# A change to a kernel

A Trainium2 kernel in raw Bass. Each change is traced through the code before it is run; then its result is given, and at the end why.

## The inputs

The reference program's inputs, by name, type and shape:

~~~text
x: float32 [32, 64, 256]
ctx_2048: float32 [32, 1601, 256]
itok_BxS_0_1023: int32 [32, 64]
L0_xattn_W_kvc: float32 [256, 64]
L0_xattn_W_dq: float32 [256, 96]
L0_xattn_W_uq: float32 [96, 2048]
L0_xattn_W_qr: float32 [96, 1024]
L0_xattn_W_uk: float32 [64, 2048]
L0_xattn_W_kr: float32 [64, 64]
L0_xattn_W_uv: float32 [64, 2048]
L0_xattn_W_o: float32 [2048, 256]
L0_attn_W_in: float32 [1160, 256]
L0_attn_conv_w: float32 [640, 4]
L0_attn_conv_b: float32 [640]
L0_attn_dt_bias: float32 [8]
L0_attn_A_log: float32 [8]
L0_attn_D: float32 [8]
L0_attn_norm_w: float32 [512]
L0_attn_W_out: float32 [256, 512]
L0_ffn_wg: float32 [32, 256]
L0_ffn_w1: float32 [32, 256, 96]
L0_ffn_v1: float32 [32, 256, 96]
L0_ffn_w2: float32 [32, 96, 256]
~~~

## The kernel

This version passes the check below. Parts that the changes do not touch are left out, as marked.

~~~python
from contextlib import ExitStack
import numpy as np
import concourse.bass as bass
from concourse import mybir
ALU = mybir.AluOpType
ACT = mybir.ActivationFunctionType
F32 = mybir.dt.float32
BF16 = mybir.dt.bfloat16
I32 = mybir.dt.int32
AX_X = mybir.AxisListType.X
P = 128
B, L, D = 32, 64, 256
NB = P // L
T = B * L // P
DC = D // P
KEYS = 128
ALL_KEYS = 1601
NKC = -(-ALL_KEYS // KEYS)
LAST = ALL_KEYS - (NKC - 1) * KEYS
LOOKBACK = 8
H, HD = 16, 128
KVC, QC, R = 64, 96, 64
NP_ = H // 2
DI, NH, PH, NS, TAPS = 512, 8, 64, 64, 4
XC = DI // P
CH = XC + 2
E, K8, F = 32, 8, 96
EG = 4
GW = EG * F
G = E // EG
GC = GW // P
NEG = -1e30
SCALE = float(1.0 / np.sqrt(np.float32(HD + R)))
LN_EPS = 1e-5
CONSTS = [("ident", P), ("same_l", P), ("later", P), ("upto", L), ("upto4", L), ("key_no", KEYS),
          ("cos_q", R), ("sin_q", R), ("cos_k", R), ("sin_k", R), ("half", 1),
          ("one", 1)]
PARAMS = [("dt_bias", NH), ("a_log", NH), ("d_skip", DI), ("norm_w", XC), ("conv_w", CH * TAPS), ("conv_b", CH)]
def columns(fields):
    at, out = 0, {}
    for name, width in fields:
        out[name] = (at, at + width)
        at += width
    return out, at
# ... lines 45 to 48 left out
    def put(name, values):
        out[:, c[name][0]:c[name][1]] = values
    def rope(pos):
        half = R // 2
        inv = (1.0 / np.float32(10000.0) ** (np.arange(half, dtype=np.float32) / half)).astype(np.float32)
        ang = pos.astype(np.float32)[:, None] * inv
        cos, sin = np.cos(ang), np.sin(ang)
        return np.concatenate([cos, cos], 1), np.concatenate([-sin, sin], 1)
# ... lines 57 to 73 left out
ORDER = ["kv", "trb", "trm", "bc", "qc", "xp", "lg", "kt", "gu0", "qup0", "conv0", "z", "qup1", "conv1", "gu1",
# ... lines 75 to 78 left out
def build(nc, xt, ctxT, seg, consts, key_tables, key_row, params, w_dq, w_qr, w_uqT, w_ukT, w_kvc, w_kvcT, w_kr, w_uvT, w_o,
# ... lines 80 to 82 left out
    with ExitStack() as ctx:
        def sb(name, shape, dt=F32):
            return ctx.enter_context(nc.sbuf_tensor(name, shape, dt))
        def sem(name):
            return ctx.enter_context(nc.semaphore(name))
# ... lines 88 to 104 left out
        def const(name):
            return c_sb[:, cc[name][0]:cc[name][1]]
        def param(name):
            return p_sb[:, pc[name][0]:pc[name][1]]
# ... lines 109 to 138 left out
        oT = sb("oT", [P, NP_, NB, L])
# ... lines 140 to 172 left out
        wide_k = q_sb
# ... lines 174 to 183 left out
        seg_out = sb("seg_out", [P, 2])
# ... lines 185 to 191 left out
        ps = ctx.enter_context(nc.psum_tensor("ps", [P, 4, 512], F32))
        ps_g = ctx.enter_context(nc.psum_tensor("ps_g", [P, 512], F32))
        ps_u = ctx.enter_context(nc.psum_tensor("ps_u", [P, 512], F32))
        ps_t = ctx.enter_context(nc.psum_tensor("ps_t", [P, 512], F32))
        ps_y = ctx.enter_context(nc.psum_tensor("ps_y", [P, 512], F32))
# ... lines 197 to 233 left out
        pt_copied = sem("pT_copied")
        pv_done = sem("pv_done")
        o_copied = sem("oT_copied")
# ... lines 237 to 283 left out
        gsilu_done = sem("gate_silu_done")
        gu_prod = sem("gate_up_product")
        h_done = sem("h_done")
        ht_done = sem("hT_done")
        ht_copied = sem("hT_copied")
        down_done = sem("down_done")
        x3_ready = sem("x3_ready")
        passed = sem("waits_passed")
        seg_fold = sem("seg_distance")
        seg_step = sem("seg_range_steps")
        flag_sum = sem("wide_flag_summed")
        flag_ready = sem("wide_flag_ready")
        w_enter = sem("wide_entered")
        w_leave = sem("wide_left")
        w_row = sem("wide_key_row_loaded")
        w_mask = sem("wide_mask_steps")
        w_loaded = sem("wide_ctx_loaded")
        w_kdone = sem("wide_keys_done")
        w_klat = sem("wide_latent_copied")
        w_kpart = sem("wide_rot_parts")
        w_krot = sem("wide_keys_rotated")
        w_kturn = sem("wide_keys_transposed")
        w_kT = sem("wide_kT_copied")
        w_q = sem("wide_q_copied")
        w_score = sem("wide_scores_done")
        w_max = sem("wide_max_done")
# ... lines 310 to 314 left out
        w_pv = sem("wide_pv_done")
        w_attn = sem("wide_o_copied")
        SOFT, GATE = 12, 7
        def reuse(eng, s, value):
            if not (isinstance(value, int) and value <= 0):
                eng.wait_ge(s, value)
        def stand_alone(eng):
            eng.sem_inc(passed, 1)
        class Steps:
            def __init__(self, eng, s, tile, per):
                self.eng, self.s, self.base, self.per, self.k = eng, s, tile * per, per, 0
            def link(self, ins):
                self.k += 1
                assert self.k <= self.per
                ins.then_inc(self.s, 1)
                self.eng.wait_ge(self.s, self.base + self.k)
        def turns(eng, run):
            run(0, True, False, False)
            run(1, True, True, False)
            run(2, True, True, True)
            with eng.Fori(3, T - 1) as n:
                run(n, True, True, True)
            run(T - 1, True, True, True)
            run(T, False, True, True)
            run(T + 1, False, False, True)
        def run_order(steps, n, attn, scan, moe):
            for name in ORDER:
                chain, fn = steps.get(name, (None, None))
                if fn is None:
                    continue
                if chain == "a" and attn:
                    fn(n)
                if chain == "s" and scan:
                    fn(n - 1)
                if chain == "m" and moe:
                    fn(n - 2)
                if chain == "next" and not (isinstance(n, int) and n + 1 >= T):
                    fn(n + 1)
        def read_flag(eng):
            eng.wait_ge(flag_ready, 1)
            return eng.value_load(wide_flag[0:1, 0:1], min_val=0, max_val=P)
        def meet(eng, s, t):
            eng.sem_inc(s, 1)
            eng.wait_ge(s, t * 3 + 3)
            stand_alone(eng)
        block = ctx.enter_context(nc.Block())
        @block.sync
        def _(sp):
            sp.dma_start(c_sb[:], consts).then_inc(s_const, 16)
            sp.dma_start(p_sb[:], params).then_inc(s_const, 16)
            sp.dma_start(seg_i[:], seg).then_inc(s_const, 16)
            n_setup = 0
            for dst, src in ((wuqT_st, w_uqT), (wukT_st, w_ukT), (wq_sb[:, :, KVC:KVC + R], w_qr),
                             (wkvcT_sb, w_kvcT), (wkr_sb[:], w_kr), (wk_sb[:, :, 0:KVC], w_kvc),
                             (wuvT_st, w_uvT), (wo_lo, w_o[:, 0:NP_, :]), (wo_hi, w_o[:, NP_:H, :]),
                             (wdq_sb[:], w_dq), (win_sb[:], w_in), (wout_sb[:], w_out), (wg_sb[:], wg)):
                sp.dma_start(dst, src).then_inc(s_wsetup, 16)
                n_setup += 16
            def load(t):
                reuse(sp, ln_out[0], t)
                sp.dma_start(x_in[:], xt[bass.ts(t, P), :]).then_inc(s_x, 16)
                reuse(sp, kv_done, t)
                sp.dma_start(ctx_sb[:].rearrange("p b c k -> p (b c k)"), ctxT[bass.ds(t * NKC * P, P), :])\
                    .then_inc(s_ctx, 16)
                reuse(sp, x1_ready, t)
                sp.dma_start(x_res[:], xt[bass.ts(t, P), :]).then_inc(s_xres, 16)
            def store(t):
                sp.wait_ge(x3_ready, t + 1)
                sp.dma_start(out[bass.ts(t, P), :], x3[:]).then_inc(s_store, 16)
            load(0)
            for dst, src in ((w1_sb, w1), (v1_sb, v1), (w2_sb, w2)):
                sp.dma_start(dst[:].rearrange("p c n -> p (c n)"), src).then_inc(s_wmoe, 16)
            load(1)
            load(2)
            with sp.Fori(2, T - 1) as n:
                load(n + 1)
                store(n - 2)
            store(T - 3)
            store(T - 2)
            store(T - 1)
            sp.wait_ge(s_store, 16 * T)
        @block.tensor
        def _(pe):
            mm = nc.tensor.matmul
            pe.wait_ge(s_const, 48)
            pe.wait_ge(s_wsetup, 16 * 13)
            for hh in range(H):
                ins = mm(ps[0:QC, hh // 8, (hh % 8) * KVC:(hh % 8 + 1) * KVC], wuqT_st[:, hh, :], wukT_st[:, hh, :],
                         start=True, stop=True)
                if hh % 8 == 7:
                    ins.then_inc(s_setup, 1)
            for c in range(DC):
                ins = mm(ps[:, 2, c * R:(c + 1) * R], wkvcT_sb[:, c * P:(c + 1) * P], wkr_sb[:], start=True, stop=True)
            ins.then_inc(s_setup, 1)
            for j in range(NP_):
                if j >= 2:
                    pe.wait_ge(s_setup_ev, 3 + j - 1)
                for e in range(2):
                    hh = 2 * j + e
                    wo = wo_lo if hh < NP_ else wo_hi
                    ins = mm((ps_g if j % 2 else ps_u)[e * KVC:(e + 1) * KVC, 0:D],
                             wuvT_st[:, hh, :], wo[:, hh % NP_, :], start=True, stop=True)
                ins.then_inc(s_setup, 1)
            pe.wait_ge(s_setup_ev, 3 + NP_)
            pe.wait_ge(s_setup_misc, 3)
            pe.wait_ge(seg_step, 2)
            mm(ps_t[0:1, 0:1], seg_out[:, 1:2], const("one"), start=True, stop=True).then_inc(flag_sum, 1)
            flag = read_flag(pe)
            def wide(t):
                with pe.If(flag > 0):
                    meet(pe, w_enter, t)
                    for b in range(NB):
                        u = t * NB + b
                        with pe.Fori(0, NKC) as c:
                            pe.wait_ge(w_loaded, u * NKC * 32 + c * 32 + 32)
                            for d in range(DC):
                                ins = mm(ps[:, 0, 0:P], wide_ctx[:, d, :], wk_sb[:, d, :], start=(d == 0),
                                         stop=(d == DC - 1))
                            ins.then_inc(w_kdone, 1)
                            pe.wait_ge(w_krot, u * NKC + c + 1)
                            nc.tensor.transpose(ps[:, 1, 0:P], wide_stage, ident).then_inc(w_kturn, 1)
                        pe.wait_ge(w_mask, t * 3 + 3)
                        pe.wait_ge(w_kT, u * NKC * 2 + NKC * 2)
                        stand_alone(pe)
                        own = slice(b * L, (b + 1) * L)
                        with pe.Fori(0, NP_) as j:
                            pe.wait_ge(w_q, u * NP_ + j + 1)
                            for q in range(-(-ALL_KEYS // 512)):
                                n = min(512, ALL_KEYS - q * 512)
                                mm(ps[:, q, 0:n], const("same_l")[own, :], wide_mask[own, q * 512:q * 512 + n],
                                   start=True, stop=False)
                                ins = mm(ps[:, q, 0:n], wide_q, wide_kT[:, q * 512:q * 512 + n], start=False, stop=True)
                            ins.then_inc(w_score, 1)
                            pe.wait_ge(w_prob, u * NP_ + j + 1)
                            for c in range(NKC):
                                n = KEYS if c < NKC - 1 else LAST
                                ins = nc.tensor.transpose(ps[0:n, c // 4, c % 4 * P:(c % 4 + 1) * P],
                                                          wide_p[:, c * KEYS:c * KEYS + n], ident)
                            ins.then_inc(w_pturn, 1)
                            pe.wait_ge(w_pT, u * NP_ * 2 + j * 2 + 2)
                            stand_alone(pe)
                            for e in range(2):
                                for c in range(NKC):
                                    n = KEYS if c < NKC - 1 else LAST
                                    ins = mm(ps_g[e * KVC:(e + 1) * KVC, 0:L], wide_k[0:n, c, 0:KVC],
                                             wide_pT[0:n, c, e * L:(e + 1) * L], start=(c == 0), stop=(c == NKC - 1))
                            ins.then_inc(w_pv, 1)
                    meet(pe, w_leave, t)
            def transpose_in(k, t, bank):
                pe.wait_ge(ln_out[k], t + 1)
                for c in range(DC):
                    ins = nc.tensor.transpose(bank[:, c * P:(c + 1) * P], xn[:, k, c * P:(c + 1) * P], ident)
                ins.then_inc(ln_tr[k], 1)
            def kv(t):
                reuse(pe, x1_ready, t)
                pe.wait_ge(s_ctx, (t + 1) * 16)
                for b in range(NB):
                    for c in range(DC):
                        ins = mm(ps[:, 0, b * P:(b + 1) * P], ctx_sb[:, b, c, :], wk_sb[:, c, :],
                                 start=(c == 0), stop=(c == DC - 1))
                ins.then_inc(kv_done, 1)
                transpose_in(0, t, ps[:, 0, D:])
            def qc(t):
                pe.wait_ge(ln_T[0], t + 1)
                for c in range(DC):
                    ins = mm(ps[0:QC, 1, 0:P], wdq_sb[:, c, :], xnT[:, 0, c, :], start=(c == 0), stop=(c == DC - 1))
                ins.then_inc(qc_done, 1)
            def kt(t):
                pe.wait_ge(k_rot, t + 1)
                for b in range(NB):
                    ins = nc.tensor.transpose(ps[:, 0, b * P:(b + 1) * P], k_sb[:, b, :], ident)
                ins.then_inc(kt_done, 1)
            def q_up(pair):
                def run(t):
                    for n in (2 * pair, 2 * pair + 1):
                        if n == 0:
                            pe.wait_ge(qc_copied, t + 1)
                        elif n == 1:
                            pe.wait_ge(kt_copied, t + 1)
                        else:
                            pe.wait_ge(q_parts, t * 12 + 3 * (n - 1))
                        mm(ps[:, 1 - n % 2, :], qcT[:], wq_sb[:, EG * n:EG * n + EG, :], start=True, stop=True)\
                            .then_inc(qup_done, 1)
                return run
            def q_transpose(pair):
                def run(t):
                    for n in (2 * pair, 2 * pair + 1):
                        if pair == 0:
                            pe.wait_ge(q_parts, t * 12 + 3 * (n + 3))
                            pe.wait_ge(q_rot, t * 4 + n + 1)
                        else:
                            pe.wait_ge(qt_copied, t * 4 + n - 1)
                            pe.wait_ge(q_rot, t * 4 + n + 1)
                        for hh in range(4):
                            ins = nc.tensor.transpose(ps[:, 1 - n % 2, hh * P:(hh + 1) * P], q_sb[:, 4 * n + hh, :],
                                                      ident)
                        ins.then_inc(qt_done, 1)
# ... lines 512 to 530 left out
            def p_transpose(b):
                def run(t):
                    if b == 0:
                        pe.wait_ge(exp_done, t * 16 + 16)
                    else:
                        pe.wait_ge(pt_copied, t * 4 + 2)
                    pe.wait_ge(prob_done, t * NB + b + 1)
                    for half in range(2):
                        for j in range(4):
                            ins = nc.tensor.transpose(ps[:, half, j * P:(j + 1) * P], probs[:, b, 4 * half + j, :],
                                                      ident)
                        ins.then_inc(pt_done, 1)
                return run
            def pv(t):
                pe.wait_ge(pt_copied, t * 4 + 4)
                for b in range(NB):
                    for e in range(2):
                        ins = mm(ps[e * KVC:(e + 1) * KVC, b, :], k_sb[:, b, 0:KVC], pT[:, b, e, :, :],
                                 start=True, stop=True)
                    ins.then_inc(pv_done, 1)
            def attn_out(t):
                pe.wait_ge(o_copied, t * NB + NB)
                for j in range(NP_):
                    ins = mm(ps[:, 0, 0:D], oT[:, j, :, :], wvo_sb[:, j, :], start=(j == 0), stop=(j == NP_ - 1))
                ins.then_inc(ao_done, 1)
            def trb(t):
                reuse(pe, yt_copied, t)
                transpose_in(1, t, ps[:, 2, :])
            def bc(t):
                pe.wait_ge(ln_T[1], t + 1)
                reuse(pe, x2_ready, t)
                for c in range(DC):
                    mm(ps[:, 3, 0:NH], xnT[:, 1, c, :], win_sb[:, c, 2 * DI + 2 * NS:2 * DI + 2 * NS + NH],
                       start=(c == 0), stop=(c == DC - 1))
                for m in range(2):
                    at = 2 * DI + m * NS
                    for c in range(DC):
                        ins = mm(ps[0:NS, 3, (m + 1) * P:(m + 2) * P], win_sb[:, c, at:at + NS], xnT[:, 1, c, :],
                                 start=(c == 0), stop=(c == DC - 1))
                ins.then_inc(bc_done, 1)
            def xp(t):
                for m in range(XC):
                    for c in range(DC):
                        ins = mm(ps[:, 2, m * P:(m + 1) * P], win_sb[:, c, DI + m * P:DI + (m + 1) * P],
                                 xnT[:, 1, c, :], start=(c == 0), stop=(c == DC - 1))
                ins.then_inc(xpart_done, 1)
            def z(t):
                pe.wait_ge(dt_raw, t + 1)
                for c in range(DC):
                    ins = mm(ps[:, 3, :], xnT[:, 1, c, :], win_sb[:, c, 0:DI], start=(c == 0), stop=(c == DC - 1))
                ins.then_inc(z_done, 1)
            def decay_(t):
                pe.wait_ge(pad_copied, t * 2 + 2)
                pe.wait_ge(decay_in_done, t + 1)
                mm(ps[:, 2, :], const("later"), decay_in[:], start=True, stop=True).then_inc(decay_sum, 1)
            def xh_(t):
                pe.wait_ge(zsilu_done, t + 1)
# ... lines 588 to 598 left out
            def scan_(t):
                pe.wait_ge(scanw_done, t + 1)
                pe.wait_ge(xhdt_done, t + 1)
                stand_alone(pe)
                for b in range(NB):
                    own = slice(b * L, (b + 1) * L)
                    for hh in range(NH):
                        ins = mm(ps[own, 3, hh * PH:(hh + 1) * PH], scan_w[own, hh, :], xh_dt[own, hh, :],
                                 start=True, stop=True)
                ins.then_inc(y_done, 1)
            def scanT(t):
                pe.wait_ge(yg_done, t + 1)
                for c in range(XC):
                    ins = nc.tensor.transpose(ps[:, 2, c * P:(c + 1) * P], y_gated[:, c * P:(c + 1) * P], ident)
                ins.then_inc(yt_done, 1)
            def scan_out(t):
                pe.wait_ge(yt_copied, t + 1)
                for c in range(XC):
                    ins = mm(ps[:, 3, 0:D], yT[:, c, :], wout_sb[:, c, :], start=(c == 0), stop=(c == XC - 1))
                ins.then_inc(so_done, 1)
            def trm(t):
                if isinstance(t, int) and t == 0:
                    pe.wait_ge(s_wmoe, 48)
                reuse(pe, ht_copied, t * G)
                transpose_in(2, t, ps_t)
            def lg(t):
                pe.wait_ge(ln_T[2], t + 1)
                reuse(pe, gu_prod, t * G)
                for c in range(DC):
                    ins = mm(ps_g[:, 0:E], xnT[:, 2, c, :], wg_sb[:, c, :], start=(c == 0), stop=(c == DC - 1))
                ins.then_inc(lg_done, 1)
            def gate_up(g):
                def run(t):
                    if g == 0:
                        pe.wait_ge(lg_copied, t + 1)
                    else:
                        pe.wait_ge(gu_prod, t * G + g)
                    for w, bank in ((w1_sb, ps_g), (v1_sb, ps_u)):
                        for c in range(DC):
                            ins = mm(bank[:, 0:GW], xnT[:, 2, c, :], w[:, c, g * GW:(g + 1) * GW],
                                     start=(c == 0), stop=(c == DC - 1))
                    ins.then_inc(gu_done, 1)
                return run
            def h_transpose(g):
                def run(t):
                    if g == 0:
                        pe.wait_ge(ln_T[2], t + 1)
                    else:
                        pe.wait_ge(ht_copied, t * G + g)
                    pe.wait_ge(h_done, t * G + g + 1)
                    for c in range(GC):
                        ins = nc.tensor.transpose(ps_t[:, c * P:(c + 1) * P], h[:, g % 2, c * P:(c + 1) * P], ident)
                    ins.then_inc(ht_done, 1)
                return run
            def down(g):
                def run(t):
                    if g == 0:
                        reuse(pe, x3_ready, t)
                    pe.wait_ge(ht_copied, t * G + g + 1)
                    for c in range(GC):
                        ins = mm(ps_y[:, 0:D], hT[:, g % 2, c, :], w2_sb[:, g * GC + c, :],
                                 start=(g == 0 and c == 0), stop=(g == G - 1 and c == GC - 1))
                    ins.then_inc(down_done, 1)
                return run
# ... lines 663 to 668 left out
                          f"pt{i}": ("a", p_transpose(i))}
            for g in range(G):
                steps |= {f"gu{g}": ("m", gate_up(g)), f"tr{g}": ("m", h_transpose(g)), f"dn{g}": ("m", down(g))}
            turns(pe, lambda n, a, s, m: run_order(steps, n, a, s, m))
        @block.scalar
        def _(act):
            fn = nc.scalar.activation
            act.wait_ge(s_const, 48)
            fn(a_neg[:], param("a_log"), ACT.Exp).then_inc(s_aexp, 1)
            flag = read_flag(act)
            def wide(t):
                with act.If(flag > 0):
                    meet(act, w_enter, t)
                    act.dma_start(wide_mask[:, 0:NKC * KEYS], key_row).then_inc(w_row, 16)
                    for b in range(NB):
                        u = t * NB + b
                        with act.Fori(0, NKC) as c:
                            act.dma_start(wide_ctx.rearrange("p c k -> p (c k)"),
                                          ctxT[bass.ds((t * NKC + c) * P, P), b * DC * KEYS:(b + 1) * DC * KEYS])\
                                .then_inc(w_loaded, 16)
                            act.dma_start(wide_table, key_tables[bass.ts(c, KEYS), :]).then_inc(w_loaded, 16)
                            act.wait_ge(w_kdone, u * NKC + c + 1)
                            fn(wide_stage[:, 0:KVC], ps[:, 0, 0:KVC], ACT.Copy).then_inc(w_klat, 1)
                            act.wait_ge(w_kturn, u * NKC + c + 1)
                            fn(wide_k[:, bass.ds(c, 1), 0:KVC], wide_stage[:, 0:KVC].unsqueeze(1), ACT.Copy)\
                                .then_inc(w_kT, 1)
                            fn(wide_kT[:, bass.ts(c, KEYS)], ps[:, 1, 0:P], ACT.Copy).then_inc(w_kT, 1)
                            act.wait_ge(w_kT, u * NKC * 2 + c * 2 + 2)
                            stand_alone(act)
                        with act.Fori(0, NP_) as j:
                            fn(wide_q.rearrange("p (e l) -> p e l", e=2), qT[:, b, bass.ds(2 * j, 2), :], ACT.Copy)\
                                .then_inc(w_q, 1)
                            act.wait_ge(w_max, u * NP_ + j + 1)
                            fn(wide_p[:, 0:ALL_KEYS], ps[:].rearrange("p a n -> p (a n)")[:, 0:ALL_KEYS], ACT.Exp,
                               bias=wide_col[:, 0:1], accum_out=wide_col[:, 1:2]).then_inc(w_exp, 1)
                            act.wait_ge(w_pturn, u * NP_ + j + 1)
                            fn(wide_pT[:, 0:NKC - 1, :],
                               ps[:, 0:3, :].rearrange("p a (c q) -> p (a c) q", q=P), ACT.Copy).then_inc(w_pT, 1)
                            fn(wide_pT[0:LAST, NKC - 1, :], ps[0:LAST, 3, 0:P], ACT.Copy).then_inc(w_pT, 1)
                    act.wait_ge(w_attn, t * NB * NP_ + NB * NP_)
                    meet(act, w_leave, t)
            def copy_T(k, t, bank):
                act.wait_ge(ln_tr[k], t + 1)
                fn(xnT[:, k, :, :], bank[:, 0:D], ACT.Copy).then_inc(ln_T[k], 1)
            def kv(t):
                act.wait_ge(kv_done, t + 1)
                act.wait_ge(ln_tr[0], t + 1)
                fn(k_sb[:, :, 0:KVC], ps[:, 0, 0:NB * P].rearrange("p (b c) -> p b c", b=NB)[:, :, 0:KVC],
                   ACT.Copy).then_inc(k_lat, 1)
                copy_T(0, t, ps[:, 0, D:])
            def qc(t):
                act.wait_ge(qc_done, t + 1)
                fn(qcT[:], ps[0:QC, 1, 0:P], ACT.Copy).then_inc(qc_copied, 1)
            def kt(t):
                act.wait_ge(kt_done, t + 1)
                fn(kT[:], ps[:, 0, 0:NB * P].rearrange("p (b k) -> p b k", b=NB), ACT.Copy).then_inc(kt_copied, 1)
            def q_up(pair):
                def run(t):
                    for n in (2 * pair, 2 * pair + 1):
                        act.wait_ge(qup_done, t * 4 + n + 1)
                        fn(q_sb[:, EG * n:EG * n + EG, 0:KVC],
                           ps[:, 1 - n % 2, :].rearrange("p (h c) -> p h c", h=EG)[:, :, 0:KVC], ACT.Copy)\
                            .then_inc(q_lat, 1)
                return run
            def q_transpose(pair):
                def run(t):
                    for n in (2 * pair, 2 * pair + 1):
                        act.wait_ge(qt_done, t * 4 + n + 1)
                        fn(qT[:, :, 4 * n:4 * n + 4, :].rearrange("p b h l -> p h b l"),
                           ps[:, 1 - n % 2, :].rearrange("p (h b l) -> p h b l", h=4, b=NB), ACT.Copy, scale=SCALE)\
                            .then_inc(qt_copied, 1)
                return run
            def score(b):
                def run(t):
                    act.wait_ge(max_done, t * NB + b + 1)
                    for j in range(NP_):
                        fn(probs[:, b, j, :], ps[:, j // 4, (j % 4) * KEYS:(j % 4 + 1) * KEYS], ACT.Exp,
                           bias=neg_max[:, b, j:j + 1], accum_out=row_sum[:, b, j:j + 1]).then_inc(exp_done, 1)
                return run
            def p_transpose(b):
                def run(t):
                    for half in range(2):
                        act.wait_ge(pt_done, t * 4 + 2 * b + half + 1)
                        fn(pT[:, b, :, 4 * half:4 * half + 4, :].rearrange("p e j l -> p j e l"),
                           ps[:, half, :].rearrange("p (j e l) -> p j e l", j=4, e=2), ACT.Copy)\
                            .then_inc(pt_copied, 1)
                return run
            def trb(t):
                copy_T(1, t, ps[:, 2, :])
            def bc(t):
                act.wait_ge(bc_done, t + 1)
                reuse(act, conv_step, t * TAPS * CH)
                fn(xpad[0:NS, XC:CH, :, TAPS - 1:],
                   ps[0:NS, 3, P:3 * P].rearrange("p (c b l) -> p c b l", c=2, b=NB), ACT.Copy).then_inc(pad_copied, 1)
            def xp(t):
                act.wait_ge(xpart_done, t + 1)
                fn(xpad[:, 0:XC, :, TAPS - 1:], ps[:, 2, :].rearrange("p (c b l) -> p c b l", c=XC, b=NB),
                   ACT.Copy).then_inc(pad_copied, 1)
                act.wait_ge(dt_abs, t + 1)
                fn(dt8[:, 2, :], dt8[:, 1, :], ACT.Exp, scale=-1.0).then_inc(dt_exp, 1)
            def z(t):
                act.wait_ge(z_done, t + 1)
                reuse(act, yg_done, t)
                fn(z_th[:], ps[:, 3, :], ACT.Tanh, scale=0.5).then_inc(zth_done, 1)
            def decay_(t):
                act.wait_ge(decay_sum, t + 1)
                reuse(act, y_done, t)
                fn(decay[:].rearrange("p h l -> p (h l)"), ps[:, 2, :], ACT.Exp).then_inc(decay_exp, 1)
            def cth(t):
                act.wait_ge(conv_step, t * TAPS * CH + TAPS * CH)
                reuse(act, xh_tr, t)
                reuse(act, gram_done, t)
                fn(conv_th[:, 0:XC], conv[:, 0:XC], ACT.Tanh, scale=0.5).then_inc(cth_done, 1)
                fn(conv_th[0:NS, XC:CH], conv[0:NS, XC:CH], ACT.Tanh, scale=0.5).then_inc(cth_done, 1)
            def xh_(t):
                act.wait_ge(xh_tr, t + 1)
                reuse(act, xhd_done, t)
                fn(xh[:], ps[:, 3, :], ACT.Copy).then_inc(xh_copied, 1)
            def scanT(t):
                act.wait_ge(yt_done, t + 1)
                fn(yT[:].rearrange("p c t -> p (c t)"), ps[:, 2, :], ACT.Copy).then_inc(yt_copied, 1)
                reuse(act, yve_done, t)
                fn(xh_d[:], y_gated[:], ACT.Square, scale=0.5, accum_out=y_ms[:]).then_inc(ysq_done, 1)
            def trm(t):
                copy_T(2, t, ps_t)
            def lg(t):
                act.wait_ge(e_neg, t + 1)
                fn(e_exp[:], logits[:], ACT.Exp, bias=neg_top[:]).then_inc(e_exp_done, 1)
            def gate_up(g):
                def run(t):
                    act.wait_ge(gu_done, t * G + g + 1)
                    reuse(act, gsilu_done, t * G + g - 1)
                    fn(g_th[:, g % 2, :], ps_g[:, 0:GW], ACT.Tanh, scale=0.5).then_inc(gth_done, 1)
                return run
            def h_transpose(g):
                def run(t):
                    act.wait_ge(ht_done, t * G + g + 1)
                    reuse(act, down_done, t * G + g - 1)
                    fn(hT[:, g % 2, :, :], ps_t[:, 0:GW], ACT.Copy).then_inc(ht_copied, 1)
                return run
# ... lines 809 to 818 left out
        def _(pool):
# ... lines 820 to 822 left out
            def rsqrt(k, t, ready, done):
                pool.wait_ge(ready, t + 1)
                gp.tensor_tensor(rstd[:, k:k + 1], var_eps[:, k:k + 1], const("half"), ALU.pow).then_inc(done, 1)
            def ln1(t):
                rsqrt(0, t, ln_ve[0], ln_rstd[0])
            def ln2(t):
                rsqrt(1, t, ln_ve[1], ln_rstd[1])
            def ln3(t):
                rsqrt(2, t, ln_ve[2], ln_rstd[2])
            def keep(t):
                pool.wait_ge(x2_ready, t + 1)
                reuse(pool, x3_ready, t)
                stand_alone(pool)
                gp.tensor_copy(x2_res[:], x2[:]).then_inc(x2_kept, 1)
            def q_up(pair):
                def run(t):
                    for n in (2 * pair, 2 * pair + 1):
                        pool.wait_ge(q_parts, t * 12 + 3 * n + 3)
                        gp.tensor_tensor(q_sb[:, EG * n:EG * n + EG, KVC:KVC + R], q_cos[:, n % 2], q_sin[:, n % 2],
                                         ALU.add).then_inc(q_rot, 1)
                return run
            def normalise(b):
                def run(t):
                    pool.wait_ge(inv_done, t * NB + b + 1)
                    gp.tensor_tensor(probs[:, b], probs[:, b],
                                     row_inv[:, b, :].unsqueeze(2).to_broadcast([P, NP_, KEYS]), ALU.mult)\
                        .then_inc(prob_done, 1)
                return run
            def z(t):
                pool.wait_ge(a_done, t + 1)
                reuse(pool, decay_sum, t)
                gp.tensor_tensor(decay_in[:], dt8[:, 9, :].unsqueeze(2).to_broadcast([P, NH, L]),
                                 const("upto").unsqueeze(1).to_broadcast([P, NH, L]), ALU.mult)\
                    .then_inc(decay_in_done, 1)
            def xh_(t):
                pool.wait_ge(xh_copied, t + 1)
                reuse(pool, ysq_done, t)
                gp.tensor_tensor(xh_d[:], xh[:], param("d_skip"), ALU.mult).then_inc(xhd_done, 1)
            def scanT(t):
                rsqrt(3, t, yve_done, yr_done)
            def weigh(g):
                def run(t):
                    if g == 0:
                        pool.wait_ge(ew_done, t + 1)
                    pool.wait_ge(gu_prod, t * G + g + 1)
                    reuse(pool, ht_done, t * G + g - 1)
                    gp.tensor_tensor(h[:, g % 2, :].rearrange("p (e f) -> p e f", e=EG),
                                     gu[:, g % 2, :].rearrange("p (e f) -> p e f", e=EG),
                                     e_w[:, g * EG:(g + 1) * EG].unsqueeze(2).to_broadcast([P, EG, F]), ALU.mult)\
                        .then_inc(h_done, 1)
                return run
# ... lines 874 to 882 left out
        def _(dve):
            v = nc.vector
            dve.wait_ge(s_const, 48)
            v.tensor_copy(same_l[:], const("same_l")).then_inc(s_setup_misc, 1)
            v.tensor_copy(seg_f[:], seg_i[:]).then_inc(s_setup_misc, 1)
            seg_abs = mask_d[:, 0:T]
            dve.wait_ge(s_setup_misc, 2)
            v.tensor_scalar(seg_abs, seg_f[:], -(KEYS - 1) / 2.0, None, ALU.add).then_inc(seg_fold, 1)
            dve.wait_ge(seg_fold, 1)
            v.scalar_tensor_tensor(seg_abs, seg_abs, -1.0, seg_abs, ALU.mult, ALU.max).then_inc(seg_fold, 1)
            dve.wait_ge(seg_fold, 2)
            v.tensor_reduce(seg_out[:, 0:1], seg_abs, AX_X, ALU.max).then_inc(seg_step, 1)
            dve.wait_ge(seg_step, 1)
            v.tensor_scalar(seg_out[:, 1:2], seg_out[:, 0:1], KEYS / 2.0, None, ALU.is_gt).then_inc(seg_step, 1)
            v.tensor_scalar(param("d_skip"), param("d_skip"), 0.5, None, ALU.mult).then_inc(s_setup_misc, 1)
            dve.wait_ge(s_aexp, 1)
            v.tensor_scalar(a_neg[:], a_neg[:], 1e30, -1.0, ALU.min, ALU.mult).then_inc(s_setup_misc, 1)
            dve.wait_ge(s_wsetup, 16 * 13)
            for c in range(XC):
                v.tensor_scalar(wout_sb[:, c, :], wout_sb[:, c, :], param("norm_w")[:, c:c + 1], 0.5,
                                ALU.mult, ALU.mult).then_inc(s_setup_misc, 1)
            for n in range(2):
                dve.wait_ge(s_setup, n + 1)
                v.tensor_copy(wq_sb[:, 8 * n:8 * n + 8, 0:KVC],
                              ps[0:QC, n, :].rearrange("p (h c) -> p h c", h=8)).then_inc(s_setup_ev, 1)
            dve.wait_ge(s_setup, 3)
            v.tensor_copy(wk_sb[:, :, KVC:KVC + R], ps[:, 2, 0:DC * R].rearrange("p (c r) -> p c r", c=DC))\
                .then_inc(s_setup_ev, 1)
            for j in range(NP_):
                dve.wait_ge(s_setup, 4 + j)
                v.tensor_copy(wvo_sb[:, j, :], (ps_g if j % 2 else ps_u)[:, 0:D]).then_inc(s_setup_ev, 1)
            dve.wait_ge(s_setup_ev, 3 + NP_)
            dve.wait_ge(s_setup_misc, 4 + XC)
            dve.wait_ge(s_pad, 1)
            dve.wait_ge(flag_sum, 1)
            v.tensor_copy(wide_flag[:], ps_t[0:1, 0:1]).then_inc(flag_ready, 1)
            flag = read_flag(dve)
            def wide(t):
                with dve.If(flag > 0):
                    meet(dve, w_enter, t)
                    own_mask = wide_mask[:, 0:ALL_KEYS]
                    dve.wait_ge(w_row, t * 16 + 16)
                    v.tensor_scalar(own_mask, own_mask, seg_f[:, bass.ds(t, 1)], None, ALU.subtract)\
                        .then_inc(w_mask, 1)
                    dve.wait_ge(w_mask, t * 3 + 1)
                    v.scalar_tensor_tensor(own_mask, own_mask, -1.0, own_mask, ALU.mult, ALU.max).then_inc(w_mask, 1)
                    dve.wait_ge(w_mask, t * 3 + 2)
                    v.tensor_scalar(own_mask, own_mask, LOOKBACK / 2.0, NEG, ALU.is_gt, ALU.mult).then_inc(w_mask, 1)
                    half = R // 2
                    for b in range(NB):
                        u = t * NB + b
                        with dve.Fori(0, NKC) as c:
                            dve.wait_ge(w_klat, u * NKC + c + 1)
                            v.tensor_tensor(wide_cos, ps[:, 0, KVC:KVC + R], wide_table[:, 0:R], ALU.mult)\
                                .then_inc(w_kpart, 1)
                            for i, k in ((0, 1), (1, 0)):
                                v.tensor_tensor(wide_sin[:, i * half:(i + 1) * half],
                                                ps[:, 0, KVC + k * half:KVC + (k + 1) * half],
                                                wide_table[:, R + i * half:R + (i + 1) * half], ALU.mult)\
                                    .then_inc(w_kpart, 1)
                            dve.wait_ge(w_kpart, u * NKC * 3 + c * 3 + 3)
                            v.tensor_tensor(wide_stage[:, KVC:KVC + R], wide_cos, wide_sin, ALU.add)\
                                .then_inc(w_krot, 1)
                        with dve.Fori(0, NP_) as j:
                            dve.wait_ge(w_score, u * NP_ + j + 1)
                            v.tensor_reduce(wide_col[:, 0:1], ps[:].rearrange("p a n -> p (a n)")[:, 0:ALL_KEYS],
                                            AX_X, ALU.max, negate=True).then_inc(w_max, 1)
                            dve.wait_ge(w_exp, u * NP_ + j + 1)
                            v.reciprocal(wide_col[:, 2:3], wide_col[:, 1:2]).then_inc(w_inv, 1)
                            dve.wait_ge(w_inv, u * NP_ + j + 1)
                            v.tensor_scalar(wide_p[:, 0:ALL_KEYS], wide_p[:, 0:ALL_KEYS], wide_col[:, 2:3], None,
                                            ALU.mult).then_inc(w_prob, 1)
                            dve.wait_ge(w_pv, u * NP_ + j + 1)
                            v.tensor_copy(oT[:, bass.ds(j, 1), b, :], ps_g[:, 0:L].unsqueeze(1)).then_inc(w_attn, 1)
                    meet(dve, w_leave, t)
            def norm(k, src, t):
                v.bn_stats(stats[:, k, :], src[:]).then_inc(ln_stat[k], 1)
                dve.wait_ge(ln_stat[k], t + 1)
                stand_alone(dve)
                v.bn_aggr(mean_var[:, k, :], stats[:, k, :]).then_inc(ln_mv[k], 1)
                dve.wait_ge(ln_mv[k], t + 1)
                v.tensor_scalar(var_eps[:, k:k + 1], mean_var[:, k, 1:2], LN_EPS, None, ALU.add).then_inc(ln_ve[k], 1)
                dve.wait_ge(ln_rstd[k], t + 1)
                reuse(dve, ln_tr[k], t)
                v.tensor_scalar(xn[:, k, :], src[:], mean_var[:, k, 0:1], rstd[:, k:k + 1], ALU.subtract, ALU.mult)\
                    .then_inc(ln_out[k], 1)
            def kv(t):
                v.tensor_scalar(mask_d[:], const("key_no"), seg_f[:, bass.ds(t, 1)], None, ALU.subtract)\
                    .then_inc(mask_step, 1)
                dve.wait_ge(mask_step, t * 2 + 1)
                v.scalar_tensor_tensor(mask_d[:], mask_d[:], -1.0, mask_d[:], ALU.mult, ALU.max)\
                    .then_inc(mask_step, 1)
                dve.wait_ge(mask_step, t * 2 + 2)
                reuse(dve, score_done, t * NB)
                v.tensor_scalar(mask[:], mask_d[:], LOOKBACK / 2.0, NEG, ALU.is_gt, ALU.mult).then_inc(mask_done, 1)
            def rotate_keys(t):
                dve.wait_ge(ln_T[0], t + 1)
                src = ps[:, 0, 0:NB * P].rearrange("p (b c) -> p b c", b=NB)
                half = R // 2
                v.tensor_tensor(k_cos[:], src[:, :, KVC:KVC + R], const("cos_k").unsqueeze(1).to_broadcast([P, NB, R]),
                                ALU.mult).then_inc(k_rot_parts, 1)
                for i, j in ((0, 1), (1, 0)):
                    v.tensor_tensor(k_sin[:, :, i * half:(i + 1) * half],
                                    src[:, :, KVC + j * half:KVC + (j + 1) * half],
                                    const("sin_k")[:, i * half:(i + 1) * half].unsqueeze(1)
                                    .to_broadcast([P, NB, half]), ALU.mult).then_inc(k_rot_parts, 1)
                dve.wait_ge(k_rot_parts, t * 3 + 3)
                v.tensor_tensor(k_sb[:, :, KVC:KVC + R], k_cos[:], k_sin[:], ALU.add).then_inc(k_rot, 1)
            def ln1(t):
                dve.wait_ge(s_x, (t + 1) * 16)
                norm(0, x_in, t)
            def ln2(t):
                dve.wait_ge(x1_ready, t + 1)
                norm(1, x1, t)
            def ln3(t):
                dve.wait_ge(x2_ready, t + 1)
                norm(2, x2, t)
            def q_up(pair):
                def run(t):
                    half = R // 2
                    for n in (2 * pair, 2 * pair + 1):
# ... lines 1004 to 1006 left out
                        v.tensor_tensor(q_cos[:, n % 2], src[:, :, KVC:KVC + R],
                                        const("cos_q").unsqueeze(1).to_broadcast([P, EG, R]), ALU.mult)\
                            .then_inc(q_parts, 1)
                        for i, j in ((0, 1), (1, 0)):
# ... lines 1011 to 1015 left out
            def score(b):
                def run(t):
                    dve.wait_ge(score_done, t * NB + b + 1)
                    v.tensor_reduce(neg_max[:, b, :], ps[:, 0:2, :].rearrange("p n (j k) -> p (n j) k", j=4),
                                    AX_X, ALU.max, negate=True).then_inc(max_done, 1)
                return run
            def invert(b):
                def run(t):
                    dve.wait_ge(exp_done, t * 16 + 8 * b + 8)
                    reuse(dve, prob_done, t * NB + b - 1)
                    v.reciprocal(row_inv[:, b, :], row_sum[:, b, :]).then_inc(inv_done, 1)
                return run
            def pv(t):
                for b in range(NB):
                    dve.wait_ge(pv_done, t * NB + b + 1)
                    v.tensor_copy(oT[:, :, b, :], ps[:, b, :].rearrange("p (j l) -> p j l", j=NP_)).then_inc(o_copied, 1)
            def attn_out(t):
                dve.wait_ge(ao_done, t + 1)
                dve.wait_ge(s_xres, (t + 1) * 16)
                v.tensor_tensor(x1[:], ps[:, 0, 0:D], x_res[:], ALU.add).then_inc(x1_ready, 1)
            def softplus(t):
                raw, absv, u, den, s, q, poly, pos, dt, a = [dt8[:, i, :] for i in range(10)]
                dve.wait_ge(pad_copied, t * 2 + 1)
                reuse(dve, a_done, t)
                v.tensor_tensor(raw, ps[:, 3, 0:NH], param("dt_bias"), ALU.add).then_inc(dt_raw, 1)
                dve.wait_ge(dt_raw, t + 1)
                v.scalar_tensor_tensor(absv, raw, -1.0, raw, ALU.mult, ALU.max).then_inc(dt_abs, 1)
# ... lines 1043 to 1056 left out
            def softplus_end(t):
                raw, absv, u, den, s, q, poly, pos, dt, a = [dt8[:, i, :] for i in range(10)]
                chain = Steps(dve, soft_end, t, 2)
                chain.link(v.scalar_tensor_tensor(poly, poly, 1.0, s, ALU.add, ALU.mult))
                chain.link(v.scalar_tensor_tensor(poly, poly, 2.0, pos, ALU.mult, ALU.add))
                reuse(dve, decay_in_done, t)
                v.tensor_tensor(a, poly, a_neg[:], ALU.mult).then_inc(a_done, 1)
                v.tensor_scalar(dt, poly, 0.5, None, ALU.mult).then_inc(dt_done, 1)
            def z(t):
                softplus_rest(t)
                softplus_end(t)
                dve.wait_ge(zth_done, t + 1)
                v.scalar_tensor_tensor(z_th[:], z_th[:], 1.0, ps[:, 3, :], ALU.add, ALU.mult).then_inc(zsilu_done, 1)
# ... lines 1070 to 1087 left out
            def cth(t):
                for i, (rows, cs) in enumerate(((slice(0, P), slice(0, XC)), (slice(0, NS), slice(XC, CH)))):
                    dve.wait_ge(cth_done, t * 2 + i + 1)
                    v.scalar_tensor_tensor(xbc[rows, cs, :].rearrange("p c t -> p (c t)"),
                                           conv_th[rows, cs].rearrange("p c b l -> p (c b l)"), 1.0,
                                           conv[rows, cs].rearrange("p c b l -> p (c b l)"), ALU.add, ALU.mult)\
                        .then_inc(xbc_done, 1)
            def xh_(t):
                dve.wait_ge(xh_copied, t + 1)
                dve.wait_ge(dt_done, t + 1)
                reuse(dve, y_done, t)
                v.tensor_tensor(xh_dt[:], ps[:, 3, :].rearrange("p (h c) -> p h c", h=NH),
                                dt8[:, 8, :].unsqueeze(2).to_broadcast([P, NH, PH]), ALU.mult).then_inc(xhdt_done, 1)
                dve.wait_ge(gram_done, t + 1)
                v.tensor_tensor(gram[:], ps[:, 2, 0:L], const("upto4"), ALU.mult).then_inc(gram_masked, 1)
                dve.wait_ge(gram_masked, t + 1)
                dve.wait_ge(decay_exp, t + 1)
                v.tensor_tensor(scan_w[:], decay[:], gram[:].unsqueeze(1).to_broadcast([P, NH, L]), ALU.mult)\
                    .then_inc(scanw_done, 1)
            def scan_(t):
                dve.wait_ge(y_done, t + 1)
                dve.wait_ge(xhd_done, t + 1)
                reuse(dve, yt_done, t)
                reuse(dve, ysq_done, t)
                v.tensor_tensor(y_sb[:], ps[:, 3, :], xh_d[:], ALU.add).then_inc(y_skip, 1)
                dve.wait_ge(y_skip, t + 1)
                dve.wait_ge(zsilu_done, t + 1)
                v.tensor_tensor(y_gated[:], y_sb[:], z_th[:], ALU.mult).then_inc(yg_done, 1)
            def scanT(t):
                dve.wait_ge(ysq_done, t + 1)
                v.tensor_scalar(var_eps[:, 3:4], y_ms[:], 1.0 / DI, LN_EPS, ALU.mult, ALU.add).then_inc(yve_done, 1)
            def scan_out(t):
                dve.wait_ge(yr_done, t + 1)
                dve.wait_ge(so_done, t + 1)
                reuse(dve, x2_kept, t)
                v.scalar_tensor_tensor(x2[:], ps[:, 3, 0:D], rstd[:, 3:4], x1[:], ALU.mult, ALU.add)\
                    .then_inc(x2_ready, 1)
            def lg(t):
                dve.wait_ge(lg_done, t + 1)
                v.tensor_copy(logits[:], ps_g[:, 0:E]).then_inc(lg_copied, 1)
                dve.wait_ge(lg_copied, t + 1)
                chain = Steps(dve, gate_step, t, GATE)
                stand_alone(dve)
                chain.link(v.max(top8[:], logits[:]))
                v.tensor_scalar(neg_top[:], top8[:, 0:1], -1.0, None, ALU.mult).then_inc(e_neg, 1)
                chain.link(v.match_replace(struck[:], top8[:], logits[:], -3e38))
                chain.link(v.tensor_tensor(chosen[:], struck[:], logits[:], ALU.not_equal))
# ... lines 1135 to 1142 left out
            def gate_up(g):
                def run(t):
                    dve.wait_ge(gth_done, t * G + g + 1)
                    reuse(dve, h_done, t * G + g - 1)
                    v.scalar_tensor_tensor(gu[:, g % 2, :], g_th[:, g % 2, :], 1.0, ps_g[:, 0:GW], ALU.add, ALU.mult)\
                        .then_inc(gsilu_done, 1)
                    dve.wait_ge(gsilu_done, t * G + g + 1)
                    v.tensor_tensor(gu[:, g % 2, :], gu[:, g % 2, :], ps_u[:, 0:GW], ALU.mult).then_inc(gu_prod, 1)
                return run
            def moe_out(t):
                dve.wait_ge(down_done, t * G + G)
                dve.wait_ge(x2_kept, t + 1)
                reuse(dve, s_store, t * 16)
                v.tensor_tensor(x3[:], ps_y[:, 0:D], x2_res[:], ALU.add).then_inc(x3_ready, 1)
            def kv_all(t):
                kv(t)
                rotate_keys(t)
# ... lines 1160 to 1171 left out
def kernel(x, ctx_2048, itok_BxS_0_1023, L0_xattn_W_kvc, L0_xattn_W_dq, L0_xattn_W_uq, L0_xattn_W_qr, L0_xattn_W_uk,
# ... lines 1173 to 1176 left out
    def a(v):
        return np.asarray(v)
    def chunks(w):
        w = a(w)
        return w.reshape(-1, P, w.shape[1]).transpose(1, 0, 2)
# ... lines 1182 to 1215 left out
    args = {k: nc.dram_tensor(k, w.shape, mybir.dt.from_np(w.dtype), kind="ExternalInput").ap()
            for k, w in arrays.items()}
    out = nc.dram_tensor("out", (B * L, D), F32, kind="ExternalOutput").ap()
# ... lines 1219 to 1222 left out
~~~

## The check

Each version is built for the chip and then run in the instruction-level simulator with its race detector on. The run must end, and the outputs must be finite and agree with the reference within bounds. A version can fail by a data race, a semaphore race, a deadlock, NaN or inf, wrong values, a read of memory that it has not written, or a refusal by the build. The simulator fills memory that was never written with NaN and refuses most reads of bytes that still belong to an earlier tile.

## Change 1, to the kernel above

~~~diff
--- before.py
+++ after.py
@@ -893,7 +893,7 @@
             dve.wait_ge(seg_fold, 2)
             v.tensor_reduce(seg_out[:, 0:1], seg_abs, AX_X, ALU.max).then_inc(seg_step, 1)
             dve.wait_ge(seg_step, 1)
-            v.tensor_scalar(seg_out[:, 1:2], seg_out[:, 0:1], KEYS / 2.0, None, ALU.is_gt).then_inc(seg_step, 1)
+            v.tensor_scalar(seg_out[:, 1:2], seg_out[:, 0:1], -1.0, None, ALU.is_gt).then_inc(seg_step, 1)
             v.tensor_scalar(param("d_skip"), param("d_skip"), 0.5, None, ALU.mult).then_inc(s_setup_misc, 1)
             dve.wait_ge(s_aexp, 1)
             v.tensor_scalar(a_neg[:], a_neg[:], 1e30, -1.0, ALU.min, ALU.mult).then_inc(s_setup_misc, 1)
~~~

### Trace

1. There is one hunk, in the DVE setup. The `tensor_scalar` on `seg_out` now compares `seg_out[:, 0:1]` with `-1.0` instead of `KEYS / 2.0` (64.0). It touches `seg_out[:, 1:2]` and still increments `seg_step` to 2. No shape, bank or semaphore changes.

2. What value comes out? `seg_abs` becomes `seg_f - 63.5`, then `scalar_tensor_tensor(... -1.0 ... ALU.mult, ALU.max)` makes it max(-x, x), which is at least 0. The row maximum is therefore at least 0, and `is_gt -1.0` gives 1.0 on all 128 partitions. The operand is a legal immediate.

3. PE computes `mm(ps_t[0:1, 0:1], seg_out[:, 1:2], const("one"))` after `seg_step >= 2`. The sum is 128 if `one` holds ones (constants are left out). `read_flag` has `max_val=P`, so 128 is on the limit but inside it. PE, ACT and DVE all read the same cell after `flag_ready`, so all three take `If(flag > 0)`. A one-sided branch, which would hang `meet`, does not arise.

4. The wide branch now runs for each of the 16 tiles. `meet` waits for `t * 3 + 3`: 3 at t=0, 24 at t=7, 48 at t=15. Three engines each add one per tile, so the values match. Tile t+1's entry increment follows the `w_leave` meeting of tile t.

5. Key loop counts: u runs 0 to 31, NKC is 13. `w_loaded` is awaited at 32 for u=0, c=0, and at 31*416+12*32+32 = 13312 last; two DMAs give 32 each trip. The wait needs both in full, so partial completions cannot satisfy it. `w_kT` rises by 2 per trip and reaches 26 per u; `w_kpart` rises by 3 per trip. All match.

6. Can a new `wide_ctx` or `wide_table` load overwrite data in use? ACT issues the next pair only after `w_kT`, which follows `w_kturn`. PE turned only after `w_krot`, so DVE finished with `wide_table` and bank 0. PE's matmul into bank 0 awaits the next load. ACT and DVE reads of bank 0 are ordered by `w_klat`, closing the collision question.

7. Head loop: `w_score`, `w_max`, `w_exp`, `w_inv`, `w_prob`, `w_pturn`, `w_pT`, `w_pv`, `w_attn` form a chain. For u=0, j=0 the thresholds are 1 (2 for `w_pT`); for u=31, j=7 they are 256 and 512; `w_attn` is awaited only once per tile, at `t * 16 + 16`. `wide_q` for j+1 is written after `w_pturn` of j, past the score reads. `wide_pT` for j+1 follows PE's next transposes, issued after PV of j; the Trainium skill's tensor-engine page says matmuls complete in program order. `ps_g` is rewritten only after the next `w_prob`, which DVE produces after its `oT` copy on its strict FIFO.

8. Chunk edges: LAST is 1601-1536 = 65. Score banks take 512, 512, 512 and 65 columns. The transpose of chunk 12 lands in `ps[0:65, 3, 0:128]`, and ACT copies those 65 rows. PV reads `wide_k[0:65, 12]` and the same rows of `wide_pT`. No unwritten row is read. The mask row load covers 1664 columns against 1601 used.

9. Are the values equal to the narrow path's? The mask uses the same segment subtraction, absolute value and `LOOKBACK / 2.0` test over all keys. Q comes from `qT`, already scaled. The mask product puts NEG outside the window before the maximum and exp, so extra keys weigh zero. `oT[:, j, b, :]` receives the same (head half, lane) layout as the narrow `pv`. Agreement also depends on `key_tables` and `key_row`, built in left-out lines.

10. Exit: could `attn_out` read `oT` early? DVE's `sem_inc` in `meet` need not mean the last copy is complete. ACT, however, waits for `w_attn` at `t*16+16` before its own `w_leave`, and PE needs all three. That closes it.

11. Entry: PE overwrites `ps` and ACT overwrites `wide_k = q_sb`. The placement of `wide` and any wait before it are in left-out lines, as are most aliases; Pool is not in `meet`. Nothing printed shows a conflicting access, but this stays the open risk.

12. Weighing: the change forces the fallback for in-range segments, where it should compute the same attention more slowly. Counts, bounds and hazards close in print. The riskiest new access is DVE's overwrite of `oT`, closed by `act.wait_ge(w_attn, t * NB * NP_ + NB * NP_)`. The forecast is a pass, with hidden aliases or entry ordering as the remaining chance of a race.

Verdict before the run: it passes the check (chance of passing: 75 in 100).

### Result

The version failed with a data race.

~~~text
PsumBankConflict: PSUM bank conflict (core 0): PE WRITE(ps) and the earlier DVE READ(ps) both use PSUM bank 0, partitions 0-31, and nothing orders them: the earlier instruction is DVE instruction #52 and engine PE is only synchronized with DVE instructions through #51.
Prior Instruction I-4550 : DVE TensorCopy wait:S[pv_done]>=1 out=[dt.float32@oT_set:[[1024, 128], [128, 8], [1, 64]]] in=[dt.float32@ps_set:[[2048, 128], [1, 512]]]  update:S[oT_copied]++1
Current Instruction I-301 :  PE Matmult wait:S[wide_ctx_loaded]>=R[PE_tmp_298] out=[dt.float32@ps_set:[[2048, 128], [1, 128]]] in=[dt.float32@wk_sb_set:[[256, 128], [1, 128]], dt.float32@conv_set:[[768, 128], [1, 128]]] start_tensor_calc=True stop_tensor_calc=False tile_size=(128, 128) tile_position=(0, 0) 
~~~

## Trying a fix

The message sets PE's `wide` matmul into `ps` bank 0, which waits for `wide_ctx_loaded`, against DVE's `TensorCopy` from bank 0 into `oT`. That copy is instruction #52, waits for `pv_done` and increments `oT_copied`: it is `pv(t)` at b=0. PE is synchronized with DVE only through #51. DVE reaches `meet(dve, w_enter, t)` with the copy perhaps in flight, and its plain `sem_inc` does not mark the copy's completion. `w_loaded` counts only ACT's DMAs. The changed `-1.0` comparison makes the flag positive and so runs this latent entry. A repair must make the entry meeting include both completed copies, `o_copied >= t * NB + NB`. Waiting in DVE before its increment protects PE's bank writes and ACT's loads together; a wait in PE would protect only PE's side.

~~~diff
--- before.py
+++ after.py
@@ -920,4 +920,5 @@
             def wide(t):
                 with dve.If(flag > 0):
+                    dve.wait_ge(o_copied, t * NB + NB)
                     meet(dve, w_enter, t)
                     own_mask = wide_mask[:, 0:ALL_KEYS]
~~~

DVE now raises `w_enter` only after both `oT` copies have completed, so PE and ACT inherit that order from the meeting. The threshold is 2 at t=0 and 32 at t=15, matching two increments per tile. The copies need only PE's earlier `pv`, so no cycle appears in print. The remaining risk is a left-out order or alias: the message already shows `wide_ctx` inside `conv_set`, and later tiles overlap the scan and expert stages. Chance of passing: 70 in 100.

The patched version passed the check.

The run confirms that the wait orders PE's first bank 0 write; the patched version was not run on a chip. The patch cures the fault, keeps the forced branch, and gives up any overlap of the `w_enter` meeting with the two copies. "A repair must make the entry meeting include both" is false: a PE wait after the meeting would order the matmul. "a wait in PE would protect only PE's side" fails for one placed before PE's own `sem_inc`.

## Why change 1 failed

The deciding rule is on the Trainium skill's PSUM page: a sequencer-only increment fires once earlier instructions are dispatched, not completed. An increment attached to the engine instruction itself, as `then_inc(o_copied, 1)` is, fires on completion. Before the change, with the flag 0, the branch was skipped, and `attn_out` waits on `o_copied` before writing bank 0.

On a chip the order is missing too, and an overlap would be a PSUM collision with wrong data. The `w_loaded` DMAs, at roughly 2 µs fixed cost, likely outlast the copy, so actual damage is unclear (not run).

The trace in hindsight. Step 11 went wrong: "Nothing printed shows a conflicting access". `pv` prints `v.tensor_copy(oT[:, :, b, :], ps[:, b, :]...)`, and `wide` prints a matmul into `ps[:, 0, 0:P]`. Both `pv` and `wide` write `oT`, and `attn_out` consumes it, so `wide` has to sit between them even though its call is not printed. A search for `o_copied` on PE's wide path finds no wait.

Step 10 had already said that DVE's `sem_inc` "need not mean the last copy is complete". It tested this only at `w_leave`, where `w_attn` closes it, and did not carry it to `w_enter`. Step 4 checked that the `meet` totals match and that a tile's entry follows the leaving of the tile before; neither says anything about completion of work issued before the entry.

Step 6 closed "the collision question" for trips inside the loop and skipped the first trip's earlier reader. Step 12 is therefore false where it says that the hazards close in print, and DVE's overwrite of `oT` was not the riskiest access: PE's first write to bank 0 was. The counts recomputed in steps 4, 5 and 10 are right, and the patched version leaves them unchanged.

To carry over. When a change turns on a branch that reuses PSUM banks, list the last reads and writes of each bank by other engines before entry. Require that their completion is ordered before the first new access, by a direct wait, through a chain of waits, or by an explicit drain that such a chain follows. A rendezvous built from bare `sem_inc` instructions does not supply that order, unless an engine that enters it has first waited for that completion or the producing engine has first executed an explicit drain.
